# A change to a kernel

A Trainium2 kernel in raw Bass. Each change is traced through the code before it is run; then its result is given, and at the end why.

## The inputs

From the reference program:

~~~python
kernel_name = 'mk_lm_tower_d1_tok_ids512_r4_a945ba'
~~~

The reference program's inputs, by name, type and shape:

~~~text
x: int32 [16, 128]
mask_BS_f1_0: float32 [16, 128]
fside_BS_emb: float32 [16, 128]
L0_tok_pos: float32 [128, 128]
L0_tok_g1: float32 [128]
L0_tok_b1: float32 [128]
L0_tok_conv_w: float32 [3, 128, 256]
L0_tok_conv_b: float32 [256]
L0_tok_g2: float32 [128]
L0_tok_b2: float32 [128]
L0_attn_Wq: float32 [128, 128]
L0_attn_Wk: float32 [128, 128]
L0_attn_Wv: float32 [128, 128]
L0_ffn_Wr: float32 [128, 16]
L0_ffn_br: float32 [16]
L0_ffn_W1: float32 [16, 128, 256]
L0_ffn_b1: float32 [16, 256]
L0_ffn_W2: float32 [16, 256, 128]
L0_ffn_b2: float32 [16, 128]
~~~

## The kernel

This version passes the check below.

~~~python
from contextlib import ExitStack
import concourse.bass as bass
from concourse import mybir
F32 = mybir.dt.float32
BF16 = mybir.dt.bfloat16
I32 = mybir.dt.int32
U32 = mybir.dt.uint32
ALU = mybir.AluOpType
ACT = mybir.ActivationFunctionType
AX_X = mybir.AxisListType.X
P = 128
LN_EPS = 1e-5
Q_THRESH = K_THRESH = 0.25
V_THRESH = 0.3
MASK_THRESH = 0.1
TOPK_FLOOR = 1e-9
TOPK = 2
RSQRT_SEED = float(0x5F3759DF)
ROW = 132
ROW_PLACE = 128
def tower_kernel(nc, x, emb, pos, g1, b1, conv_w, conv_b, g2, b2, Wq, Wk, Wv, Wr, br, W1, fb1, W2, fb2, out):
    SEQS, L = x.shape
    ROWS_EMB, D = emb.shape
    TAPS = conv_w.shape[0]
    EXPERTS, _, HID = W1.shape
    assert L == P and D == P and HID == 2 * P
    T = SEQS * L
    GS = 4
    GROUPS = SEQS // GS
    N = GS * L
    PAD = TAPS - 1
    REGION = T + P
    DUMMY = EXPERTS * REGION
    SLOTS = DUMMY + P
    FULL = TOPK * T // P
    TILES = FULL + EXPERTS
    U = 16
    assert TILES % U == 0
    NOWHERE = 1 << 20
    slots = nc.dram_tensor("slots", [SLOTS, ROW], F32).ap()
    parts = nc.dram_tensor("parts", [TOPK * T, D], F32).ap()
    with ExitStack() as ctx:
        def sb(name, shape, dt=F32):
            return ctx.enter_context(nc.sbuf_tensor(name, shape, dt))
        def sem(name):
            return ctx.enter_context(nc.semaphore(name))
        bank = [ctx.enter_context(nc.psum_tensor(f"bank{i}", [P, 512], F32)) for i in range(8)]
        ids_i = sb("ids_i", [SEQS, L], I32)
        ids_f = sb("ids_f", [SEQS, 4, L])
        ids_b = sb("ids_b", [SEQS, L], BF16)
        emb_sb = sb("emb_sb", [ROWS_EMB, D])
        pos_sb = sb("pos_sb", [P, D])
        rows4 = sb("rows4", [4, P])
        cols4 = sb("cols4", [P, 4])
        convw_sb = sb("convw_sb", [P, TAPS, 2 * D])
        wqkv = sb("wqkv", [P, 3, D])
        wqkvT = sb("wqkvT", [P, 3, D])
        g2_bc = sb("g2_bc", [P, D])
        b2_bc = sb("b2_bc", [P, D])
        wr_sb = sb("wr_sb", [P, EXPERTS])
        br_row = sb("br_row", [1, EXPERTS])
        ones_row = sb("ones_row", [1, P])
        w1_sb = sb("w1_sb", [P, EXPERTS, HID])
        w2_sb = sb("w2_sb", [P, EXPERTS, 2, D])
        fb1_bc = sb("fb1_bc", [P, EXPERTS, HID])
        fb2_bc = sb("fb2_bc", [P, EXPERTS, D])
        ident = sb("ident", [P, P])
        ident_b = sb("ident_b", [P, P], BF16)
        ones_b = sb("ones_b", [P, P], BF16)
        before_b = sb("before_b", [P, P], BF16)
        causal = sb("causal", [P, P])
        part_id = sb("part_id", [P, 1])
        expert_id = sb("expert_id", [P, EXPERTS])
        region_at = sb("region_at", [P, EXPERTS])
        tile_id = sb("tile_id", [P, FULL])
        zero_rows = sb("zero_rows", [P, ROW])
        onehot = sb("onehot", [ROWS_EMB, GROUPS, N])
        work_a = sb("work_a", [P, GROUPS, N])
        work_b = sb("work_b", [P, GROUPS, N])
        work_c = sb("work_c", [P, GROUPS, N])
        work_d = sb("work_d", [P, GROUPS, N])
        x1T = sb("x1T", [P, GROUPS, GS, PAD + L])
        h0 = sb("h0", [P, GROUPS, N])
        h1 = sb("h1", [P, GROUPS, N])
        spike_q = sb("spike_q", [P, GROUPS, N], BF16)
        spike_k = sb("spike_k", [P, GROUPS, N], BF16)
        spike_v = sb("spike_v", [P, GROUPS, N], BF16)
        routed = sb("routed", [P, GROUPS, N], BF16)
        stage = sb("stage", [P, TOPK, GROUPS, GS, ROW])
        LNS = 4
        stats = sb("stats", [P, LNS, GROUPS, GS, 6])
        mean_var = sb("mean_var", [P, LNS * GROUPS, GS, 2])
        rs_work = sb("rs_work", [P, 10, LNS * GROUPS, GS])
        logits = sb("logits", [P, GROUPS * GS, EXPERTS])
        top8 = sb("top8", [P, GROUPS * GS, 8])
        top8_at = sb("top8_at", [P, GROUPS * GS, 8], U32)
        chosen = sb("chosen", [P, GROUPS, TOPK, GS * EXPERTS])
        chosen_b = sb("chosen_b", [P, GROUPS, GS * EXPERTS], BF16)
        group_sum = sb("group_sum", [P, GROUPS, EXPERTS])
        chosen_sum = sb("chosen_sum", [P, GROUPS + 1, EXPERTS], BF16)
        rank_of = sb("rank_of", [P, GROUPS, TOPK, GS * EXPERTS])
        slot_f = sb("slot_f", [P, GROUPS, TOPK * GS])
        slot_of = sb("slot_of", [P, GROUPS, TOPK, GS], I32)
        shifted = sb("shifted", [P, GROUPS * GS, EXPERTS])
        exps = sb("exps", [P, GROUPS * GS, EXPERTS])
        top_shifted = sb("top_shifted", [P, GROUPS * GS, TOPK])
        top_exps = sb("top_exps", [P, GROUPS * GS, TOPK])
        top_probs = sb("top_probs", [P, GROUPS * GS, TOPK])
        w_work = sb("w_work", [P, 5, GROUPS * GS])
        w_top = sb("w_top", [P, GROUPS * GS, TOPK])
        count_i = sb("count_i", [P, EXPERTS], I32)
        tiles_i = sb("tiles_i", [P, EXPERTS], I32)
        tiles_f = sb("tiles_f", [P, EXPERTS])
        zeros_e = sb("zeros_e", [P, EXPERTS])
        tiles_upto = sb("tiles_upto", [P, EXPERTS])
        skip_rows = sb("skip_rows", [P, EXPERTS])
        done_before = sb("done_before", [P, FULL, EXPERTS])
        skipped = sb("skipped", [P, FULL, EXPERTS])
        tile_expert = sb("tile_expert", [P, FULL])
        tile_w = sb("tile_w", [P, FULL], I32)
        tile_skip = sb("tile_skip", [P, FULL])
        tile_row_f = sb("tile_row_f", [P, FULL])
        tile_row = sb("tile_row", [P, FULL], I32)
        tail_row = sb("tail_row", [P, EXPERTS], I32)
        xt = sb("xt", [P, U, ROW])
        xtT = sb("xtT", [P, 2, P])
        hid = sb("hid", [P, 2, HID])
        act_h = sb("act_h", [P, 2, HID])
        act_hT = sb("act_hT", [P, 2, HID])
        y_sb = work_a[:].rearrange("p g (s d) -> p (g s) d", d=D)
        ids_in, emb_in, rows_in, conv_in, qkv_in = map(sem, ("ids_in", "emb_in", "rows_in", "conv_in", "qkv_in"))
        gb2_in, router_in, w1_in, w2_in, fb_in = map(sem, ("gb2_in", "router_in", "w1_in", "w2_in", "fb_in"))
        consts_ready = sem("consts_ready")
        pool_chain, dve_chain = sem("pool_chain"), sem("dve_chain")
        ids_ready, ids_spread, onehot_ready = map(sem, ("ids_ready", "ids_spread", "onehot_ready"))
        cols_psum, cols_ready, qkvT_psum, qkvT_ready = map(sem, ("cols_psum", "cols_ready", "qkvT_psum", "qkvT_ready"))
        x0_psum, x0_used = sem("x0_psum"), sem("x0_used")
        stats_ready = [sem(f"stats{i}_ready") for i in range(LNS)]
        ln_ready = [sem(f"ln{i}_ready") for i in range(LNS)]
        normed = [sem(f"normed{i}") for i in range(LNS)]
        xhatT_psum, x1T_ready, convg_psum, conva_psum = map(sem, ("xhatT_psum", "x1T_ready", "convg_psum", "conva_psum"))
        tanh_ready, a_ready, glu_ready, z_psum, scaled_ready, h0_ready = map(
            sem, ("tanh_ready", "a_ready", "glu_ready", "z_psum", "scaled_ready", "h0_ready"))
        xaT_psum, xaT_ready, qkv_psum, spikes_ready = map(sem, ("xaT_psum", "xaT_ready", "qkv_psum", "spikes_ready"))
        score_psum, routed_ready, attn_psum, h1_ready = map(sem, ("score_psum", "routed_ready", "attn_psum", "h1_ready"))
        xfT_psum, xfT_ready, logits_psum = map(sem, ("xfT_psum", "xfT_ready", "logits_psum"))
        logits_ready, shifted_ready, exp_ready, chosen_ready, rank_psum, slots_ready = map(
            sem, ("logits_ready", "shifted_ready", "exp_ready", "chosen_ready", "rank_psum", "slots_ready"))
        count_psum, count_ready, table_ready = map(sem, ("count_psum", "count_ready", "table_ready"))
        staged = sem("staged")
        rows_out, zeros_out, dummy_out = map(sem, ("rows_out", "zeros_out", "dummy_out"))
        xt_in = [sem(f"xt_in{i}") for i in range(U)]
        placed = [sem(f"placed{i}") for i in range(U)]
        t_xT_psum, t_xT, t_h_psum, t_h, t_act, t_actT_psum, t_actT, t_y_psum, t_y = map(
            sem, ("t_xT_psum", "t_xT", "t_h_psum", "t_h", "t_act", "t_actT_psum", "t_actT", "t_y_psum", "t_y"))
        parts_in = [sem(f"parts_in{g}") for g in range(GROUPS)]
        base_ready, stored = sem("base_ready"), sem("stored")
        scaled_y, y_out = [sem(f"scaled_y{g}") for g in range(GROUPS)], [sem(f"y_out{g}") for g in range(GROUPS)]
        def blocks(ap, s):
            return ap[:, s * P:(s + 1) * P]
        def by_seq(ap, n=P):
            return ap.rearrange("p (s n) -> p s n", n=n)
        EARLY = dict(x0=-2, weights=4, stats0=1, rsqrt0=3, ln0=5, xhatT=7, x1T=8, convg=9, conva=13, tanh=10, a=18)
        STAGES = dict(x1=13.5, glu=15, z=16, stats1=17, rsqrt1=17.1, ln1=19, scale=20, h0=20.5, stats2=21, rsqrt2=21.1, ln2=23, xaT=27, xaTout=27.2, qkv=28, spikes=29, score=31, mask=32, attn=33.5, h1out=33.7, stats3=34, rsqrt3=34.1, ln3=38, copy=43, xfT=38.5, xfTout=39, logits=39.5, logitsout=39.7, choose=41, rank=47, slot=49, scatter=53)
        EARLY_PERIOD, PERIOD = 13, 16
        def front(**program):
            order = [(start + EARLY_PERIOD * g, g, stage) for stage, start in EARLY.items() for g in range(GROUPS)]
            order += [(start + PERIOD * g, g, stage) for stage, start in STAGES.items() for g in range(GROUPS)]
            for _, g, stage in sorted(order):
                if stage in program:
                    program[stage](g)
        def norm_at(which, g):
            return slice(which * GROUPS + g, which * GROUPS + g + 1)
        def rsqrt(dve, link, at):
            v, y, y2, h, q, z, a, b = (rs_work[:, i, at, :] for i in range(8))
            link(dve.tensor_scalar(v, mean_var[:, at, :, 1], LN_EPS, None, ALU.add))
            link(dve.tensor_scalar(y.bitcast(I32), v.bitcast(I32), -0.5, RSQRT_SEED, ALU.mult, ALU.add))
            link(dve.tensor_tensor(y2, y, y, ALU.mult))
            link(dve.tensor_tensor(h, y2, v, ALU.mult))
            link(dve.scalar_tensor_tensor(out=q, in0=h, scalar=-10 / 3, in1=h, op0=ALU.add, op1=ALU.mult))
            link(dve.scalar_tensor_tensor(out=z, in0=q, scalar=5.0, in1=y, op0=ALU.add, op1=ALU.mult))
            link(dve.scalar_tensor_tensor(out=a, in0=z, scalar=-0.5 * 0.375 ** 3, in1=v, op0=ALU.mult, op1=ALU.mult))
            link(dve.tensor_tensor(b, a, z, ALU.mult))
            link(dve.scalar_tensor_tensor(out=rs_work[:, 8, at, :], in0=b, scalar=1.5 * 0.375, in1=z, op0=ALU.add,
                                          op1=ALU.mult))
            return dve.scalar_tensor_tensor(out=rs_work[:, 9, at, :], in0=mean_var[:, at, :, 0], scalar=-1.0,
                                            in1=rs_work[:, 8, at, :], op0=ALU.mult, op1=ALU.mult)
        def rsqrt_pool(pool, link, at):
            var, mean = mean_var[:, at, :, 1], mean_var[:, at, :, 0]
            v, y, y2, h, q, z, a, b, rstd, shift = (rs_work[:, i, at, :] for i in range(10))
            link(pool.tensor_scalar(v, var, LN_EPS, None, ALU.add))
            link(pool.tensor_scalar(y.bitcast(I32), v.bitcast(I32), -0.5, RSQRT_SEED, ALU.mult, ALU.add))
            link(pool.tensor_tensor(y2, y, y, ALU.mult))
            link(pool.tensor_tensor(h, y2, v, ALU.mult))
            link(pool.tensor_scalar(q, h, -10 / 3, None, ALU.add))
            link(pool.tensor_tensor(a, q, h, ALU.mult))
            link(pool.tensor_scalar(b, a, 5.0, None, ALU.add))
            link(pool.tensor_tensor(z, b, y, ALU.mult))
            link(pool.tensor_tensor(y2, z, z, ALU.mult))
            link(pool.tensor_tensor(h, y2, v, ALU.mult))
            link(pool.tensor_scalar(q, h, -0.5 * 0.375 ** 3, 1.5 * 0.375, ALU.mult, ALU.add))
            link(pool.tensor_tensor(rstd, q, z, ALU.mult))
            link(pool.tensor_tensor(a, mean, rstd, ALU.mult))
            return pool.tensor_scalar(shift, a, -1.0, None, ALU.mult)
        TILE_STEPS = dict(load_expert=0, turn_x=0, evacuate_x=0, first=1, add_b1=1, gelu=2, turn_act=3,
                          evacuate_act=3, second=4, add_b2=4)
        def experts(**program):
            for step in range(TILES + max(TILE_STEPS.values())):
                for name, run in program.items():
                    if 0 <= step - TILE_STEPS[name] < TILES:
                        run(step - TILE_STEPS[name])
        def experts_of(eng):
            of = {}
            def load_expert(j):
                if j < FULL:
                    e = eng.value_load(tile_w[0:1, j:j + 1], min_val=0, max_val=EXPERTS - 1)
                    of[j] = bass.ds(e, 1)
                else:
                    of[j] = slice(j - FULL, j - FULL + 1)
            return load_expert, of.__getitem__
        def flat(ap):
            return ap.rearrange("p o n -> p (o n)")
        work = dict(xhat=work_b, tanh=work_c, a=work_d, glu=work_a, zhat=work_b, scaled=work_c, xa=work_a, xaT=work_b, xfT=work_d)
        def zero_fill(eng, e):
            n = eng.value_load(count_i[0:1, e:e + 1], min_val=0, max_val=T)
            eng.dma_start(slots[bass.ds(n + e * REGION, P), :], zero_rows[:]).then_inc(zeros_out, 16)
        block = ctx.enter_context(nc.Block())
        @block.sync
        def _(sp):
            sp.dma_start(ids_i[:], x).then_inc(ids_in, 16)
            sp.dma_start(emb_sb[:], emb).then_inc(emb_in, 16)
            sp.dma_start(pos_sb[:], pos).then_inc(emb_in, 16)
            for i, row in enumerate((g1, b1, conv_b[0:D], conv_b[D:2 * D])):
                sp.dma_start(rows4[i:i + 1, :], row.rearrange("(o n) -> o n", o=1)).then_inc(rows_in, 16)
            sp.dma_start(convw_sb[:], conv_w.rearrange("w i o -> i w o")).then_inc(conv_in, 16)
            for i, w in enumerate((Wq, Wk, Wv)):
                sp.dma_start(wqkv[:, i, :], w).then_inc(qkv_in, 16)
            sp.dma_start(g2_bc[:], g2.partition_broadcast(P)).then_inc(gb2_in, 16)
            sp.dma_start(b2_bc[:], b2.partition_broadcast(P)).then_inc(gb2_in, 16)
            sp.dma_start(wr_sb[:], Wr).then_inc(router_in, 16)
            sp.dma_start(br_row[:], br.rearrange("(o n) -> o n", o=1)).then_inc(router_in, 16)
            sp.dma_start(w1_sb[:], W1.rearrange("e d h -> d e h")).then_inc(w1_in, 16)
            sp.dma_start(w2_sb[:], W2.rearrange("e (c p) d -> p e c d", p=P)).then_inc(w2_in, 16)
            sp.dma_start(fb1_bc[:].rearrange("p e h -> p (e h)"),
                         fb1.rearrange("e h -> (e h)").partition_broadcast(P)).then_inc(fb_in, 16)
            sp.dma_start(fb2_bc[:].rearrange("p e d -> p (e d)"),
                         fb2.rearrange("e d -> (e d)").partition_broadcast(P)).then_inc(fb_in, 16)
            sp.wait_ge(consts_ready, 2)
            sp.dma_start(slots[DUMMY:DUMMY + P, :], zero_rows[:]).then_inc(dummy_out, 16)
            sp.wait_ge(count_ready, 1)
            for e in range(EXPERTS // 2):
                zero_fill(sp, e)
            sp.wait_ge(table_ready, 1)
            sp.wait_ge(dummy_out, 16)
            sp.wait_ge(rows_out, 16 * TOPK * SEQS)
            for j in range(TILES):
                u = j % U
                if j < FULL:
                    row = sp.value_load(tile_row[0:1, j:j + 1], min_val=0, max_val=DUMMY)
                else:
                    row = sp.value_load(tail_row[0:1, j - FULL:j - FULL + 1], min_val=0, max_val=DUMMY - P)
                if j == FULL:
                    sp.wait_ge(zeros_out, 16 * EXPERTS)
                if j >= U:
                    sp.wait_ge(placed[u], 16 * (j // U))
                sp.dma_start(xt[:, u, :], slots[bass.ds(row, P), :]).then_inc(xt_in[u], 16)
            for u in range(U):
                sp.wait_ge(placed[u], 16 * (TILES // U))
            both = parts.rearrange("(k b p) d -> k p b d", k=TOPK, p=P)
            for g in range(GROUPS):
                for k, buf in enumerate((work_a, work_b)):
                    sp.dma_start(by_seq(buf[:, g, :]), both[k, :, g * GS:(g + 1) * GS, :]).then_inc(parts_in[g], 16)
            tokens = out.rearrange("b t d -> t b d")
            for g in range(GROUPS):
                sp.wait_ge(y_out[g], 1)
                sp.dma_start(tokens[:, g * GS:(g + 1) * GS, :],
                             by_seq((work_c, work_b)[g % 2][:, g, :])).then_inc(stored, 16)
            sp.wait_ge(stored, 16 * GROUPS)
        @block.gpsimd
        def _(pool):
            done = [0]
            def link(ins):
                done[0] += 1
                ins.then_inc(pool_chain, 1)
                pool.wait_ge(pool_chain, done[0])
            link(pool.memset(ident[:], 0.0))
            pool.iota(part_id[:], pattern=[[0, 1]], base=0, channel_multiplier=1, allow_small_or_imprecise_dtypes=True)
            link(pool.affine_select(out=ident[:], in_=ident[:], compare_op=ALU.not_equal, fill=1.0, base=0,
                                    pattern=[[-1, P]], channel_multiplier=1))
            pool.tensor_copy(ident_b[:], ident[:]).then_inc(consts_ready, 1)
            pool.memset(x1T[:, :, :, 0:PAD], 0.0)
            pool.memset(ones_b[:], 1.0)
            pool.memset(ones_row[:], 1.0)
            pool.memset(zero_rows[:], 0.0)
            pool.memset(zeros_e[:], 0.0)
            pool.memset(causal[:], 1.0)
            pool.memset(stage[:, :, :, :, D:], 0.0)
            link(pool.memset(chosen_sum[:, 0, :], 0.0))
            pool.affine_select(out=causal[:], in_=causal[:], compare_op=ALU.is_ge, fill=0.0, base=0,
                               pattern=[[1, P]], channel_multiplier=-1)
            pool.affine_select(out=before_b[:], in_=ones_b[:], compare_op=ALU.is_gt, fill=0.0, base=0,
                               pattern=[[1, P]], channel_multiplier=-1)
            pool.iota(expert_id[:], pattern=[[1, EXPERTS]], base=0, channel_multiplier=0,
                      allow_small_or_imprecise_dtypes=True)
            pool.iota(region_at[:], pattern=[[REGION, EXPERTS]], base=0, channel_multiplier=0,
                      allow_small_or_imprecise_dtypes=True)
            pool.iota(tile_id[:], pattern=[[1, FULL]], base=0, channel_multiplier=0,
                      allow_small_or_imprecise_dtypes=True)
            for k in range(TOPK):
                pool.iota(stage[:, k, :, :, ROW_PLACE:ROW_PLACE + 1].bitcast(I32), pattern=[[N, GROUPS], [P, GS], [0, 1]],
                          base=k * T, channel_multiplier=1)
            pool.memset(zero_rows[:, ROW_PLACE:ROW_PLACE + 1].bitcast(I32), NOWHERE).then_inc(consts_ready, 1)
            pool.wait_ge(consts_ready, 2)
            def rsqrt_x0(g):
                if g >= 1:
                    pool.wait_ge(stats_ready[0], g + 1)
                    rsqrt_pool(pool, link, norm_at(0, g)).then_inc(ln_ready[0], 1)
            def scale_g2(g):
                if g == 0:
                    pool.wait_ge(gb2_in, 32)
                pool.wait_ge(normed[1], g + 1)
                pool.tensor_tensor(by_seq(work["scaled"][:, g, :]), by_seq(work["zhat"][:, g, :]),
                                   g2_bc[:].unsqueeze(1).broadcast_to([P, GS, D]), ALU.mult).then_inc(scaled_ready, 1)
            def scatter_rows(g):
                pool.wait_ge(staged, g + 1)
                pool.wait_ge(slots_ready, g + 1)
                for s in range(GS):
                    for k in range(TOPK):
                        pool.indirect_dma_start(
                            out=slots, out_offset=bass.IndirectOffsetOnAxis(
                                ap=slot_of[:, g, k, s:s + 1].bitcast(U32), axis=0),
                            in_=stage[:, k, g, s, :], in_offset=None).then_inc(rows_out, 16)
            front(rsqrt0=rsqrt_x0, scale=scale_g2, scatter=scatter_rows)
            last_place = pool.to_reg(TOPK * T - 1)
            for j in range(TILES):
                u = j % U
                pool.wait_ge(t_y, j + 1)
                pool.indirect_dma_start(
                    out=parts, out_offset=bass.IndirectOffsetOnAxis(ap=xt[:, u, ROW_PLACE:ROW_PLACE + 1].bitcast(U32), axis=0),
                    in_=y_sb[:, u, :], in_offset=None, bounds_check=last_place,
                    oob_is_err=False).then_inc(placed[u], 16)
            pool.wait_ge(base_ready, 1)
            for g in range(1, GROUPS, 2):
                pool.wait_ge(scaled_y[g], 1)
                link(pool.tensor_tensor(work_a[:, g, :], work_d[:, g, :], h0[:, g, :], ALU.add))
                pool.tensor_tensor(work_b[:, g, :], work_a[:, g, :], work_c[:, g, :], ALU.add).then_inc(y_out[g], 1)
        @block.scalar
        def _(act):
            def weights(g):
                if g == 0:
                    act.wait_ge(cols_psum, 1)
                    act.activation(cols4[:, 0:2], bank[7][:, 0:2], ACT.Copy)
                    act.activation(cols4[:, 2:4], bank[7][:, 2:4], ACT.Copy, scale=0.5).then_inc(cols_ready, 1)
                    act.wait_ge(qkvT_psum, 1)
                    act.activation(wqkvT[:].rearrange("p w n -> p (w n)"), bank[6][:, 0:3 * D],
                                   ACT.Copy).then_inc(qkvT_ready, 1)
                    act.wait_ge(cols_ready, 1)
            def normalise(g, which, src, dst):
                act.wait_ge(ln_ready[which], g + 1)
                at = which * GROUPS + g
                for s in range(GS):
                    last = act.activation(dst[s], src[s], ACT.Identity, scale=rs_work[:, 8, at, s:s + 1],
                                          bias=rs_work[:, 9, at, s:s + 1])
                last.then_inc(normed[which], 1)
            def parts_of(buf, g):
                return [blocks(buf[:, g, :], s) for s in range(GS)]
            def norm_x0(g):
                normalise(g, 0, [blocks(bank[0], s) for s in range(GS)], parts_of(work["xhat"], g))
            def evacuate_x1T(g):
                act.wait_ge(xhatT_psum, g + 1)
                act.activation(x1T[:, g, :, PAD:], by_seq(bank[0][:]), ACT.Identity, scale=cols4[:, 0:1],
                               bias=cols4[:, 1:2]).then_inc(x1T_ready, 1)
            def gate_tanh(g):
                act.wait_ge(convg_psum, g + 1)
                act.activation(work["tanh"][:, g, :], bank[2][:], ACT.Tanh, scale=0.5,
                               bias=cols4[:, 3:4]).then_inc(tanh_ready, 1)
            def gate_a(g):
                act.wait_ge(conva_psum, g + 1)
                act.activation(work["a"][:, g, :], bank[3][:], ACT.Identity, scale=0.5,
                               bias=cols4[:, 2:3]).then_inc(a_ready, 1)
            def norm_z(g):
                normalise(g, 1, [blocks(bank[1], s) for s in range(GS)], parts_of(work["zhat"], g))
            def norm_h0(g):
                normalise(g, 2, parts_of(h0, g), parts_of(work["xa"], g))
            def evacuate_xaT(g):
                act.wait_ge(xaT_psum, g + 1)
                act.activation(work["xaT"][:, g, :], bank[1][:], ACT.Copy).then_inc(xaT_ready, 1)
            def evacuate_h1(g):
                act.wait_ge(attn_psum, g + 1)
                act.activation(h1[:, g, :], bank[4][:], ACT.Copy).then_inc(h1_ready, 1)
            def norm_h1(g):
                normalise(g, 3, parts_of(h1, g), [stage[:, 0, g, s, 0:D] for s in range(GS)])
            def copy_rows(g):
                act.wait_ge(normed[3], g + 1)
                act.activation(stage[:, 1, g, :, 0:D], stage[:, 0, g, :, 0:D], ACT.Copy).then_inc(staged, 1)
            def evacuate_xfT(g):
                act.wait_ge(xfT_psum, g + 1)
                act.activation(work["xfT"][:, g, :], bank[6][:], ACT.Copy).then_inc(xfT_ready, 1)
            def copy_logits(g):
                act.wait_ge(logits_psum, g + 1)
                act.activation(logits[:, g * GS:(g + 1) * GS, :].rearrange("p s e -> p (s e)"),
                               bank[7][:, 0:GS * EXPERTS], ACT.Copy).then_inc(logits_ready, 1)
            front(weights=weights, ln0=norm_x0, x1T=evacuate_x1T, tanh=gate_tanh, a=gate_a, logitsout=copy_logits, ln1=norm_z, ln2=norm_h0, xaTout=evacuate_xaT, h1out=evacuate_h1, ln3=norm_h1,
                  copy=copy_rows, xfTout=evacuate_xfT)
            act.wait_ge(shifted_ready, 1)
            act.activation(exps[:], shifted[:], ACT.Exp)
            act.activation(top_exps[:], top_shifted[:], ACT.Exp).then_inc(exp_ready, 1)
            act.wait_ge(count_ready, 1)
            for e in range(EXPERTS // 2, EXPERTS):
                zero_fill(act, e)
            def evacuate_x(j):
                b = j % 2
                act.wait_ge(t_xT_psum, j + 1)
                act.activation(xtT[:, b, :], bank[b][:, 0:P], ACT.Copy).then_inc(t_xT, 1)
            def gelu(j):
                b = j % 2
                act.wait_ge(t_h, j + 1)
                act.activation(act_h[:, b, :], hid[:, b, :], ACT.Gelu).then_inc(t_act, 1)
            def evacuate_act(j):
                b = j % 2
                act.wait_ge(t_actT_psum, j + 1)
                act.activation(act_hT[:, b, :], bank[4 + b][:, 0:HID], ACT.Copy).then_inc(t_actT, 1)
            experts(evacuate_x=evacuate_x, evacuate_act=evacuate_act, gelu=gelu)
            act.wait_ge(base_ready, 1)
            for g in range(1, GROUPS, 2):
                act.wait_ge(parts_in[g], 32)
                for s in range(GS):
                    act.activation(blocks(work_d[:, g, :], s), blocks(work_a[:, g, :], s), ACT.Identity,
                                   scale=w_top[:, g * GS + s, 0:1])
                    last = act.activation(blocks(work_c[:, g, :], s), blocks(work_b[:, g, :], s), ACT.Identity,
                                          scale=w_top[:, g * GS + s, 1:2])
                last.then_inc(scaled_y[g], 1)
        @block.vector
        def _(dve):
            done = [0]
            def link(ins):
                done[0] += 1
                ins.then_inc(dve_chain, 1)
                dve.wait_ge(dve_chain, done[0])
            dve.wait_ge(ids_in, 16)
            link(dve.tensor_scalar(ids_f[:, 0, :], ids_i[:], 0.0, float(ROWS_EMB), ALU.is_lt, ALU.mult))
            link(dve.tensor_tensor(ids_f[:, 1, :], ids_f[:, 0, :], ids_i[:], ALU.add))
            dve.tensor_scalar(ids_b[:], ids_f[:, 1, :], 0.0, float(ROWS_EMB - 1), ALU.max,
                              ALU.min).then_inc(ids_ready, 1)
            dve.wait_ge(consts_ready, 1)
            for g in range(GROUPS):
                dve.wait_ge(ids_spread, g + 1)
                dve.tensor_scalar(onehot[:, g, :], bank[2 + g][0:ROWS_EMB, :], part_id[0:ROWS_EMB, :], None,
                                  ALU.is_equal).then_inc(onehot_ready, 1)
            def layer_stats(g, which, src):
                for s in range(GS):
                    last = dve.bn_stats(stats[:, which, g, s, :], blocks(src, s))
                link(last)
                for s in range(GS):
                    last = dve.bn_aggr(mean_var[:, which * GROUPS + g, s, :], stats[:, which, g, s, :])
                last.then_inc(stats_ready[which], 1)
            def scale_and_shift(which, g):
                dve.wait_ge(stats_ready[which], g + 1)
                rsqrt(dve, link, norm_at(which, g)).then_inc(ln_ready[which], 1)
            def stats_x0(g):
                if g == 1:
                    dve.wait_ge(consts_ready, 2)
                dve.wait_ge(x0_psum, g + 1)
                layer_stats(g, 0, bank[0])
            def rsqrt_x0(g):
                if g == 0:
                    scale_and_shift(0, g)
            def glu(g):
                dve.wait_ge(tanh_ready, g + 1)
                dve.wait_ge(a_ready, g + 1)
                dve.scalar_tensor_tensor(out=work["glu"][:, g, :], in0=work["tanh"][:, g, :], scalar=1.0,
                                         in1=work["a"][:, g, :], op0=ALU.add, op1=ALU.mult).then_inc(glu_ready, 1)
            def stats_z(g):
                dve.wait_ge(z_psum, g + 1)
                layer_stats(g, 1, bank[1])
            def rsqrt_z(g):
                scale_and_shift(1, g)
            def make_h0(g):
                dve.wait_ge(scaled_ready, g + 1)
                dve.tensor_tensor(by_seq(h0[:, g, :]), by_seq(work["scaled"][:, g, :]),
                                  b2_bc[:].unsqueeze(1).broadcast_to([P, GS, D]), ALU.add).then_inc(h0_ready, 1)
            def stats_h0(g):
                dve.wait_ge(h0_ready, g + 1)
                layer_stats(g, 2, h0[:, g, :])
            def rsqrt_h0(g):
                scale_and_shift(2, g)
            def spikes(g):
                dve.wait_ge(qkv_psum, g + 1)
                dve.tensor_scalar(spike_q[:, g, :], bank[4][:], Q_THRESH, None, ALU.is_ge)
                dve.tensor_scalar(spike_k[:, g, :], bank[5][:], K_THRESH, None, ALU.is_ge)
                dve.tensor_scalar(spike_v[:, g, :], bank[6][:], V_THRESH, None, ALU.is_ge).then_inc(spikes_ready, 1)
            def route_mask(g):
                dve.wait_ge(score_psum, g + 1)
                dve.scalar_tensor_tensor(out=by_seq(routed[:, g, :]), in0=by_seq(bank[5][:]), scalar=MASK_THRESH,
                                         in1=causal[:].unsqueeze(1).broadcast_to([P, GS, P]), op0=ALU.is_gt,
                                         op1=ALU.mult).then_inc(routed_ready, 1)
            def stats_h1(g):
                dve.wait_ge(h1_ready, g + 1)
                layer_stats(g, 3, h1[:, g, :])
            def rsqrt_h1(g):
                scale_and_shift(3, g)
            def by_expert(ap):
                return ap.rearrange("p (s e) -> p s e", e=EXPERTS)
            def choose(g):
                dve.wait_ge(logits_ready, g + 1)
                seqs = slice(g * GS, (g + 1) * GS)
                for s in range(g * GS, (g + 1) * GS):
                    last = dve.max(top8[:, s, :], logits[:, s, :])
                link(last)
                for s in range(g * GS, (g + 1) * GS):
                    last = dve.max_index(top8_at[:, s, :], top8[:, s, :], logits[:, s, :])
                link(last)
                both = [P, TOPK, GS, EXPERTS]
                link(dve.tensor_tensor(chosen[:, g, :, :].rearrange("p k (s e) -> p k s e", e=EXPERTS),
                                       expert_id[:].unsqueeze(1).unsqueeze(1).broadcast_to(both),
                                       top8_at[:, seqs, 0:TOPK].rearrange("p s k -> p k s").unsqueeze(3)
                                       .broadcast_to(both), ALU.is_equal))
                dve.tensor_tensor(chosen_b[:, g, :], chosen[:, g, 0, :], chosen[:, g, 1, :],
                                  ALU.add).then_inc(chosen_ready, 1)
                dve.wait_ge(chosen_ready, 2 * g + 1)
                counts = chosen_b[:, g, :].rearrange("p (s e) -> p e s", e=EXPERTS)
                link(dve.tensor_reduce(group_sum[:, g, :], counts, AX_X, ALU.add))
                dve.tensor_tensor(chosen_sum[:, g + 1, :], group_sum[:, g, :], chosen_sum[:, g, :],
                                  ALU.add).then_inc(chosen_ready, 1)
            def slots_of(g):
                dve.wait_ge(rank_psum, g + 1)
                link(dve.tensor_tensor(rank_of[:, g, :, :], chosen[:, g, :, :],
                                       bank[7][:, 64:64 + GS * EXPERTS].unsqueeze(1)
                                       .broadcast_to([P, TOPK, GS * EXPERTS]), ALU.mult))
                link(dve.tensor_reduce(slot_f[:, g, :], rank_of[:, g, :, :].rearrange("p k (s e) -> p (k s) e", e=EXPERTS),
                                       AX_X, ALU.add))
                dve.tensor_copy(slot_of[:, g, :, :].rearrange("p k s -> p (k s)"),
                                slot_f[:, g, :]).then_inc(slots_ready, 1)
            front(stats0=stats_x0, rsqrt0=rsqrt_x0, glu=glu, stats1=stats_z, rsqrt1=rsqrt_z, h0=make_h0,
                  stats2=stats_h0, rsqrt2=rsqrt_h0, spikes=spikes, mask=route_mask, stats3=stats_h1, rsqrt3=rsqrt_h1, choose=choose, slot=slots_of)
            dve.wait_ge(count_psum, 1)
            dve.tensor_copy(count_i[:], bank[7][:, 128:128 + EXPERTS]).then_inc(count_ready, 1)
            dve.wait_ge(count_ready, 1)
            link(dve.tensor_scalar(tiles_i[:], count_i[:], P.bit_length() - 1, None, ALU.logical_shift_right))
            link(dve.tensor_copy(tiles_f[:], tiles_i[:]))
            dve.tensor_scalar(skip_rows[:], tiles_f[:], -float(P), float(REGION), ALU.mult, ALU.add)
            dve.scalar_tensor_tensor(out=tail_row[:], in0=tiles_f[:], scalar=float(P), in1=region_at[:], op0=ALU.mult,
                                     op1=ALU.add)
            link(dve.tensor_tensor_scan(tiles_upto[:], tiles_f[:], zeros_e[:], 0.0, ALU.add, ALU.add))
            every = [P, FULL, EXPERTS]
            link(dve.tensor_tensor(done_before[:], tile_id[:].unsqueeze(2).broadcast_to(every),
                                   tiles_upto[:].unsqueeze(1).broadcast_to(every), ALU.is_ge))
            dve.tensor_tensor(skipped[:], done_before[:], skip_rows[:].unsqueeze(1).broadcast_to(every), ALU.mult)
            link(dve.tensor_reduce(tile_expert[:], done_before[:], AX_X, ALU.add))
            link(dve.tensor_reduce(tile_skip[:], skipped[:], AX_X, ALU.add))
            dve.tensor_scalar(tile_w[:], tile_expert[:], float(EXPERTS - 1), None, ALU.min)
            link(dve.scalar_tensor_tensor(out=tile_row_f[:], in0=tile_id[:], scalar=float(P), in1=tile_skip[:],
                                          op0=ALU.mult, op1=ALU.add))
            dve.tensor_scalar(tile_row[:], tile_row_f[:], float(DUMMY), None, ALU.min).then_inc(table_ready, 1)
            largest = top8[:, :, 0:1]
            dve.tensor_tensor(shifted[:], logits[:], largest.broadcast_to([P, GROUPS * GS, EXPERTS]), ALU.subtract)
            dve.tensor_tensor(top_shifted[:], top8[:, :, 0:TOPK], largest.broadcast_to([P, GROUPS * GS, TOPK]),
                              ALU.subtract).then_inc(shifted_ready, 1)
            dve.wait_ge(h1_ready, GROUPS)
            for g in range(GROUPS):
                last = dve.tensor_tensor(by_seq(h0[:, g, :]), by_seq(h1[:, g, :]), stage[:, 0, g, :, 0:D], ALU.add)
            link(last)
            dve.wait_ge(exp_ready, 1)
            link(dve.tensor_reduce(w_work[:, 0, :], exps[:], AX_X, ALU.add))
            link(dve.reciprocal(w_work[:, 1, :], w_work[:, 0, :]))
            link(dve.tensor_tensor(top_probs[:], top_exps[:],
                                   w_work[:, 1, :].unsqueeze(2).broadcast_to([P, GROUPS * GS, TOPK]), ALU.mult))
            link(dve.tensor_tensor(w_work[:, 2, :], top_probs[:, :, 0], top_probs[:, :, 1], ALU.add))
            link(dve.tensor_scalar(w_work[:, 3, :], w_work[:, 2, :], TOPK_FLOOR, None, ALU.max))
            link(dve.reciprocal(w_work[:, 4, :], w_work[:, 3, :]))
            dve.tensor_tensor(w_top[:], top_probs[:],
                                   w_work[:, 4, :].unsqueeze(2).broadcast_to([P, GROUPS * GS, TOPK]),
                                   ALU.mult).then_inc(base_ready, 1)
            dve.wait_ge(table_ready, 1)
            dve.wait_ge(fb_in, 32)
            load_expert, expert_of = experts_of(dve)
            def add_b1(j):
                b = j % 2
                dve.wait_ge(t_h_psum, j + 1)
                dve.tensor_tensor(hid[:, b, :], bank[2 + b][:, 0:HID], flat(fb1_bc[:, expert_of(j), :]),
                                  ALU.add).then_inc(t_h, 1)
            def add_b2(j):
                u, b = j % U, j % 2
                dve.wait_ge(t_y_psum, j + 1)
                dve.tensor_tensor(y_sb[:, u, :], bank[6 + b][:, 0:D], flat(fb2_bc[:, expert_of(j), :]),
                                  ALU.add).then_inc(t_y, 1)
            experts(load_expert=load_expert, add_b2=add_b2, add_b1=add_b1)
            dve.wait_ge(base_ready, 1)
            for g in range(0, GROUPS, 2):
                dve.wait_ge(parts_in[g], 32)
                for s in range(GS):
                    last = dve.scalar_tensor_tensor(
                        out=blocks(work_d[:, g, :], s), in0=blocks(work_a[:, g, :], s), scalar=w_top[:, g * GS + s, 0:1],
                        in1=blocks(h0[:, g, :], s), op0=ALU.mult, op1=ALU.add)
                link(last)
                for s in range(GS):
                    last = dve.scalar_tensor_tensor(
                        out=blocks(work_c[:, g, :], s), in0=blocks(work_b[:, g, :], s), scalar=w_top[:, g * GS + s, 1:2],
                        in1=blocks(work_d[:, g, :], s), op0=ALU.mult, op1=ALU.add)
                last.then_inc(y_out[g], 1)
        @block.tensor
        def _(pe):
            pe.wait_ge(consts_ready, 1)
            pe.wait_ge(ids_ready, 1)
            for g in range(GROUPS):
                for s in range(GS):
                    b = g * GS + s
                    last = pe.matmul(blocks(bank[2 + g][0:ROWS_EMB, :], s),
                                     ident_b[0:SEQS, b:b + 1].broadcast_to([SEQS, ROWS_EMB]), ids_b[:],
                                     start=True, stop=True)
                last.then_inc(ids_spread, 1)
            def weights(g):
                if g == 0:
                    pe.wait_ge(onehot_ready, GROUPS)
                    pe.wait_ge(rows_in, 64)
                    pe.transpose(bank[7][:, 0:4], rows4[:], ident[0:4, 0:4]).then_inc(cols_psum, 1)
                    pe.wait_ge(qkv_in, 48)
                    for i in range(3):
                        last = pe.transpose(bank[6][:, i * D:(i + 1) * D], wqkv[:, i, :], ident[:])
                    last.then_inc(qkvT_psum, 1)
                    pe.wait_ge(consts_ready, 2)
            def turn(dst, src):
                for s in range(GS):
                    last = pe.transpose(blocks(dst, s), src[s], ident[:])
                return last
            def parts_of(buf, g):
                return [blocks(buf[:, g, :], s) for s in range(GS)]
            def lookup(g):
                if g == 0:
                    pe.wait_ge(emb_in, 32)
                if g >= 1:
                    pe.wait_ge(x1T_ready, g)
                pe.matmul(by_seq(bank[0][:]), ident[:], pos_sb[:].unsqueeze(1).broadcast_to([P, GS, D]),
                          start=True, stop=False)
                pe.wait_ge(onehot_ready, g + 1)
                for s in range(GS):
                    last = pe.matmul(blocks(bank[0], s), blocks(onehot[:, g, :], s), emb_sb[:], start=False,
                                     stop=(s == GS - 1))
                last.then_inc(x0_psum, 1)
            def turn_xhat(g):
                pe.wait_ge(normed[0], g + 1)
                turn(bank[0], parts_of(work["xhat"], g)).then_inc(xhatT_psum, 1)
            def conv(half, g, free, full):
                if g == 0:
                    pe.wait_ge(conv_in, 16)
                pe.wait_ge(x1T_ready, g + 1)
                if g >= 1:
                    pe.wait_ge(free, g)
                acc = bank[3 - half]
                for w in range(TAPS):
                    last = pe.matmul(by_seq(acc[:]), convw_sb[:, w, half * D:(half + 1) * D],
                                     x1T[:, g, :, w:w + L], start=(w == 0), stop=(w == TAPS - 1))
                last.then_inc(full, 1)
            def conv_gate(g):
                conv(1, g, tanh_ready, convg_psum)
            def conv_a(g):
                conv(0, g, a_ready, conva_psum)
            def add_x1(g):
                pe.wait_ge(x1T_ready, g + 1)
                if g >= 1:
                    pe.wait_ge(xaT_ready, g)
                for s in range(GS):
                    pe.matmul(blocks(bank[1], s), x1T[:, g, s, PAD:], ident[:], start=(s == 0), stop=False)
            def add_glu(g):
                pe.wait_ge(glu_ready, g + 1)
                for s in range(GS):
                    last = pe.matmul(blocks(bank[1], s), blocks(work["glu"][:, g, :], s), ident[:], start=False,
                                     stop=(s == GS - 1))
                last.then_inc(z_psum, 1)
            def turn_xa(g):
                pe.wait_ge(normed[2], g + 1)
                turn(bank[1], parts_of(work["xa"], g)).then_inc(xaT_psum, 1)
            def project(g):
                if g == 0:
                    pe.wait_ge(qkvT_ready, 1)
                pe.wait_ge(xaT_ready, g + 1)
                if g >= 1:
                    pe.wait_ge(h1_ready, g)
                    pe.wait_ge(xfT_ready, g)
                xaT = work["xaT"][:, g, :]
                pe.matmul(bank[4][:], wqkvT[:, 0, :], xaT, start=True, stop=True)
                pe.matmul(bank[5][:], wqkvT[:, 1, :], xaT, start=True, stop=True)
                for s in range(GS):
                    last = pe.matmul(blocks(bank[6], s), blocks(xaT, s), wqkvT[:, 2, :], start=True, stop=True)
                last.then_inc(qkv_psum, 1)
            def score(g):
                pe.wait_ge(spikes_ready, g + 1)
                for s in range(GS):
                    last = pe.matmul(blocks(bank[5], s), blocks(spike_k[:, g, :], s), blocks(spike_q[:, g, :], s),
                                     start=True, stop=True)
                last.then_inc(score_psum, 1)
                pe.matmul(bank[4][:], ident[:], h0[:, g, :], start=True, stop=False)
            def attend(g):
                pe.wait_ge(routed_ready, g + 1)
                for s in range(GS):
                    last = pe.matmul(blocks(bank[4], s), blocks(routed[:, g, :], s), blocks(spike_v[:, g, :], s),
                                     start=False, stop=(s == GS - 1))
                last.then_inc(attn_psum, 1)
            def turn_xf(g):
                pe.wait_ge(normed[3], g + 1)
                turn(bank[6], [stage[:, 0, g, s, 0:D] for s in range(GS)]).then_inc(xfT_psum, 1)
            def router(g):
                if g == 0:
                    pe.wait_ge(router_in, 32)
                pe.wait_ge(xfT_ready, g + 1)
                if g >= 1:
                    pe.wait_ge(slots_ready, g)
                pe.matmul(bank[7][:, 0:GS * EXPERTS].rearrange("p (s e) -> p s e", e=EXPERTS), ones_row[:],
                          br_row[:].unsqueeze(1).broadcast_to([1, GS, EXPERTS]), start=True, stop=False)
                for s in range(GS):
                    last = pe.matmul(bank[7][:, s * EXPERTS:(s + 1) * EXPERTS], blocks(work["xfT"][:, g, :], s),
                                     wr_sb[:], start=False, stop=(s == GS - 1))
                last.then_inc(logits_psum, 1)
            def rank(g):
                pe.wait_ge(chosen_ready, 2 * g + 1)
                ranks = bank[7][:, 64:64 + GS * EXPERTS]
                pe.matmul(ranks.rearrange("p (s e) -> p s e", e=EXPERTS), ones_row[:],
                          region_at[0:1, :].unsqueeze(1).broadcast_to([1, GS, EXPERTS]), start=True, stop=False)
                pe.matmul(ranks, before_b[:], chosen_b[:, g, :], start=False, stop=False)
                for s in range(GS - 1):
                    behind = GS - 1 - s
                    pe.matmul(ranks[:, (s + 1) * EXPERTS:].rearrange("p (s e) -> p s e", e=EXPERTS), ones_b[:],
                              chosen_b[:, g, s * EXPERTS:(s + 1) * EXPERTS].unsqueeze(1)
                              .broadcast_to([P, behind, EXPERTS]), start=False, stop=False)
                pe.matmul(ranks.rearrange("p (s e) -> p s e", e=EXPERTS), ones_b[:],
                          chosen_sum[:, g, :].unsqueeze(1).broadcast_to([P, GS, EXPERTS]),
                          start=False, stop=True).then_inc(rank_psum, 1)
                if g == GROUPS - 1:
                    pe.wait_ge(slots_ready, GROUPS)
                    pe.matmul(bank[7][:, 128:128 + EXPERTS], ones_b[:], chosen_sum[:, GROUPS, :],
                              start=True, stop=True).then_inc(count_psum, 1)
            front(weights=weights, x0=lookup, xhatT=turn_xhat, convg=conv_gate, conva=conv_a, x1=add_x1, z=add_glu, xaT=turn_xa, qkv=project, score=score, attn=attend,
                  xfT=turn_xf, logits=router, rank=rank)
            pe.wait_ge(table_ready, 1)
            pe.wait_ge(w1_in, 16)
            pe.wait_ge(w2_in, 16)
            load_expert, expert_of = experts_of(pe)
            def turn_x(j):
                u, b = j % U, j % 2
                pe.wait_ge(xt_in[u], 16 * (j // U + 1))
                pe.transpose(bank[b][:, 0:P], xt[:, u, 0:D], ident[:]).then_inc(t_xT_psum, 1)
            def first(j):
                b = j % 2
                pe.wait_ge(t_xT, j + 1)
                pe.matmul(bank[2 + b][:, 0:HID], xtT[:, b, :], flat(w1_sb[:, expert_of(j), :]),
                          start=True, stop=True).then_inc(t_h_psum, 1)
            def turn_act(j):
                b = j % 2
                pe.wait_ge(t_act, j + 1)
                for c in range(2):
                    last = pe.transpose(bank[4 + b][:, c * P:(c + 1) * P], act_h[:, b, c * P:(c + 1) * P], ident[:])
                last.then_inc(t_actT_psum, 1)
            def second(j):
                b = j % 2
                pe.wait_ge(t_actT, j + 1)
                if j == TILES - 1:
                    pe.wait_ge(t_y, j - 1)
                for c in range(2):
                    last = pe.matmul(bank[6 + b][:, 0:D], act_hT[:, b, c * P:(c + 1) * P],
                                     flat(w2_sb[:, expert_of(j), c, :]), start=(c == 0), stop=(c == 1))
                last.then_inc(t_y_psum, 1)
            experts(load_expert=load_expert, turn_x=turn_x, turn_act=turn_act, second=second, first=first)
_INS = ["x", "fside_BS_emb", "L0_tok_pos", "L0_tok_g1", "L0_tok_b1", "L0_tok_conv_w", "L0_tok_conv_b", "L0_tok_g2",
        "L0_tok_b2", "L0_attn_Wq", "L0_attn_Wk", "L0_attn_Wv", "L0_ffn_Wr", "L0_ffn_br", "L0_ffn_W1", "L0_ffn_b1",
        "L0_ffn_W2", "L0_ffn_b2"]
def kernel(**inputs):
    import numpy as _np
    import concourse.bacc as _bacc
    from concourse import mybir as _mybir
    from concourse.bass_utils import run_bass_kernel_spmd as _run
    nc = _bacc.Bacc("TRN2", target_bir_lowering=False, num_devices=1)
    arrays, args = {}, []
    for name in _INS:
        a = _np.ascontiguousarray(inputs[name])
        arrays[f"in_{name}_dram"] = a
        args.append(nc.dram_tensor(f"in_{name}_dram", a.shape, _mybir.dt.from_np(a.dtype), kind="ExternalInput").ap())
    args.append(nc.dram_tensor("out_0_dram", (16, 128, 128), _mybir.dt.float32, kind="ExternalOutput").ap())
    tower_kernel(nc, *args)
    r = _run(nc, [arrays], core_ids=[0])
    return r.results[0]["out_0_dram"]
~~~

## The check

Each version is built for the chip and then run in the instruction-level simulator with its race detector on. The run must end, and the outputs must be finite and agree with the reference within bounds. A version can fail by a data race, a semaphore race, a deadlock, NaN or inf, wrong values, a read of memory that it has not written, or a refusal by the build. The simulator fills memory that was never written with NaN and refuses most reads of bytes that still belong to an earlier tile. The race detector takes semaphore waits and drains, with what follows from them, as order. Queue order serves between TensorE's matmuls and transposes, except in the row-tile case below; on another engine it does not order a compute instruction's write after an earlier compute instruction's read, whatever the distance. It also counts as data races, when nothing orders them, two engines on one PSUM bank and 32-partition quadrant, reads included; two matmuls from different row tiles of one tiling mode into one bank and quadrant; and two Pool instructions in which different Q7 cores both read or both write the same 16 partitions, the cores being counted from each operand's start partition. A wait on an engine's compute instruction covers its earlier compute instructions. Most reads of SBUF or PSUM bytes last written under another tensor's name are refused, padding included.

## Change 1, to the kernel above

~~~diff
--- before.py
+++ after.py
@@ -160,9 +160,9 @@
             return ap[:, s * P:(s + 1) * P]
         def by_seq(ap, n=P):
             return ap.rearrange("p (s n) -> p s n", n=n)
-        EARLY = dict(x0=-2, weights=4, stats0=1, rsqrt0=3, ln0=5, xhatT=7, x1T=8, convg=9, conva=13, tanh=10, a=18)
+        EARLY = dict(x0=0, weights=0.5, stats0=1, rsqrt0=2, ln0=3, xhatT=4, x1T=5, convg=7, conva=9, tanh=8, a=12)
         STAGES = dict(x1=13.5, glu=15, z=16, stats1=17, rsqrt1=17.1, ln1=19, scale=20, h0=20.5, stats2=21, rsqrt2=21.1, ln2=23, xaT=27, xaTout=27.2, qkv=28, spikes=29, score=31, mask=32, attn=33.5, h1out=33.7, stats3=34, rsqrt3=34.1, ln3=38, copy=43, xfT=38.5, xfTout=39, logits=39.5, logitsout=39.7, choose=41, rank=47, slot=49, scatter=53)
-        EARLY_PERIOD, PERIOD = 13, 16
+        EARLY_PERIOD, PERIOD = 6, 16
         def front(**program):
             order = [(start + EARLY_PERIOD * g, g, stage) for stage, start in EARLY.items() for g in range(GROUPS)]
             order += [(start + PERIOD * g, g, stage) for stage, start in STAGES.items() for g in range(GROUPS)]
@@ -384,7 +384,7 @@
                 normalise(g, 2, parts_of(h0, g), parts_of(work["xa"], g))
             def evacuate_xaT(g):
                 act.wait_ge(xaT_psum, g + 1)
-                act.activation(work["xaT"][:, g, :], bank[1][:], ACT.Copy).then_inc(xaT_ready, 1)
+                act.activation(work["xaT"][:, g, :], bank[0][:], ACT.Copy).then_inc(xaT_ready, 1)
             def evacuate_h1(g):
                 act.wait_ge(attn_psum, g + 1)
                 act.activation(h1[:, g, :], bank[4][:], ACT.Copy).then_inc(h1_ready, 1)
@@ -395,7 +395,7 @@
                 act.activation(stage[:, 1, g, :, 0:D], stage[:, 0, g, :, 0:D], ACT.Copy).then_inc(staged, 1)
             def evacuate_xfT(g):
                 act.wait_ge(xfT_psum, g + 1)
-                act.activation(work["xfT"][:, g, :], bank[6][:], ACT.Copy).then_inc(xfT_ready, 1)
+                act.activation(work["xfT"][:, g, :], bank[3][:], ACT.Copy).then_inc(xfT_ready, 1)
             def copy_logits(g):
                 act.wait_ge(logits_psum, g + 1)
                 act.activation(logits[:, g * GS:(g + 1) * GS, :].rearrange("p s e -> p (s e)"),
@@ -658,7 +658,7 @@
             def add_x1(g):
                 pe.wait_ge(x1T_ready, g + 1)
                 if g >= 1:
-                    pe.wait_ge(xaT_ready, g)
+                    pe.wait_ge(normed[1], g)
                 for s in range(GS):
                     pe.matmul(blocks(bank[1], s), x1T[:, g, s, PAD:], ident[:], start=(s == 0), stop=False)
             def add_glu(g):
@@ -669,14 +669,17 @@
                 last.then_inc(z_psum, 1)
             def turn_xa(g):
                 pe.wait_ge(normed[2], g + 1)
-                turn(bank[1], parts_of(work["xa"], g)).then_inc(xaT_psum, 1)
+                if g == 0:
+                    pe.wait_ge(x1T_ready, GROUPS)
+                else:
+                    pe.wait_ge(xaT_ready, g)
+                turn(bank[0], parts_of(work["xa"], g)).then_inc(xaT_psum, 1)
             def project(g):
                 if g == 0:
                     pe.wait_ge(qkvT_ready, 1)
                 pe.wait_ge(xaT_ready, g + 1)
                 if g >= 1:
                     pe.wait_ge(h1_ready, g)
-                    pe.wait_ge(xfT_ready, g)
                 xaT = work["xaT"][:, g, :]
                 pe.matmul(bank[4][:], wqkvT[:, 0, :], xaT, start=True, stop=True)
                 pe.matmul(bank[5][:], wqkvT[:, 1, :], xaT, start=True, stop=True)
@@ -698,7 +701,11 @@
                 last.then_inc(attn_psum, 1)
             def turn_xf(g):
                 pe.wait_ge(normed[3], g + 1)
-                turn(bank[6], [stage[:, 0, g, s, 0:D] for s in range(GS)]).then_inc(xfT_psum, 1)
+                if g == 0:
+                    pe.wait_ge(a_ready, GROUPS)
+                else:
+                    pe.wait_ge(xfT_ready, g)
+                turn(bank[3], [stage[:, 0, g, s, 0:D] for s in range(GS)]).then_inc(xfT_psum, 1)
             def router(g):
                 if g == 0:
                     pe.wait_ge(router_in, 32)
~~~

### Trace

1. The diff, hunk by hunk.
- `EARLY` and `EARLY_PERIOD`: new starts for x0, weights, stats0, rsqrt0, ln0, xhatT, x1T, convg, conva, tanh and a, with period 13 -> 6. Every engine's issue order changes.
- `evacuate_xaT`: reads `bank[0]` instead of `bank[1]`.
- `evacuate_xfT`: reads `bank[3]` instead of `bank[6]`.
- `add_x1`: waits `normed[1]` >= g instead of `xaT_ready` >= g before writing bank 1.
- `turn_xa`: writes bank 0; adds `x1T_ready` >= GROUPS (g = 0) or `xaT_ready` >= g.
- `project`: loses `xfT_ready` >= g; it writes banks 4, 5 and 6.
- `turn_xf`: writes bank 3; adds `a_ready` >= GROUPS (g = 0) or `xfT_ready` >= g.

2. Schedule. `SEQS` is 16 from the shape of `x`, so GROUPS = 4. `front` issues one globally sorted list, each engine taking its own stages. No cycle arises if every wait names a stage earlier in that list. Early starts by group:
- x0 0, 6, 12, 18; stats0 1, 7, 13, 19; rsqrt0 2, 8, 14, 20.
- ln0 3, 9, 15, 21; xhatT 4, 10, 16, 22; x1T 5, 11, 17, 23.
- convg 7, 13, 19, 25; tanh 8, 14, 20, 26; conva 9, 15, 21, 27; a 12, 18, 24, 30.

3. Does each early wait look backwards? `lookup(g)` needs `x1T_ready` >= g, and x1T(g-1) is at 6g-1 against 6g. `convg(g)` needs tanh(g-1), at 6g+2 against 6g+7. `conva(g)` needs a(g-1), at 6g+6 against 6g+9. `glu` at 15, 31, 47, 63 needs a(g) at 12, 18, 24, 30. All look backwards.

4. Do ties break this?
- At 16, PE issues z(0) before xhatT(2). z(0) needs glu(0) at 15, which needs a(0) at 12. Nothing there needs xhatT(2).
- At 20, Pool issues scale(0) before rsqrt0(3). scale needs ln1(0) at 19, which precedes ln0(3) at 21 on ACT.
- At 23, ACT issues ln2(0) before x1T(3). ln2(0) needs rsqrt2(0) at 21.1, whose chain is scale 20, h0 20.5, stats2 21.
- At 27, PE issues xaT(0) before conva(3). xaT(0) needs ln2(0) and x1T(3), both at 23, and x1T(3) needs only xhatT(3) at 22.

No cycle appears.

5. Does weights at 0.5 disturb the constants? PE runs x0(0), then `pe.wait_ge(onehot_ready, GROUPS)`. DVE produces all four one-hots before its `front`, so that is met. PE's `consts_ready` >= 2 still precedes convg(0) at 7, which covers the memset of the `x1T` padding. ACT's `cols_ready` wait precedes x1T(0) at 5, so `cols4` is written by then. DVE takes `consts_ready` >= 2 in stats0(1) at 7, before `causal` or `expert_id` is read.

6. Can `ln_ready[0]`, raised by both DVE and Pool, be met by the wrong increment? Pool's first needs `stats_ready[0]` >= 2, hence lookup(1), hence `x1T_ready` >= 1, hence ACT already past `ln_ready[0]` >= 1. Later Pool increments are in order. The semaphores newly waited on by PE (`normed[1]`, `x1T_ready`, `a_ready`, `xaT_ready`, `xfT_ready`) each have ACT as their sole incrementer and stay monotone. No ambiguous wait.

7. In `front`, bank 1 after the change holds only add_x1 and add_glu, read by `stats_z` on DVE and `norm_z` on ACT. Is `normed[1]` >= g enough for both readers? `norm_z(g-1)` starts after `ln_ready[1]` >= g, raised by DVE after `stats_ready[1]`, so the DVE reads have finished too. For g = 1, add_x1 at 29.5 waits for ln1(0) at 19; for g = 3, at 61.5, for ln1(2) at 51. The `start=(s == 0)` matmul clears the bank's written-bits and the rest overwrite clear columns or accumulate, as the Trainium skill's PSUM page describes. Nothing else opens a group in that bank meanwhile. Closed.

8. Bank 0. The last early use is x1T(3), read by ACT. Could `turn_xa(0)` at 27 overwrite live x0 or xhat data? `pe.wait_ge(x1T_ready, GROUPS)` needs four increments, so x1T(3) has been read. It follows `xhatT_psum`, `normed[0]` and the DVE statistics, covering every earlier bank-0 reader. x0(3) at 18 and xhatT(3) at 22 precede 27 on PE, so no later PE write returns to x0. For g = 1..3, `xaT_ready` >= g releases the bank after the previous evacuation. The ACT read waits `xaT_psum` and names bank 0, matching the writer.

9. Bank 3. DVE reads its one-hot spread before `onehot_ready`, waited on in weights. conva runs at 9, 15, 21, 27; ACT reads at a. `turn_xf(0)` at 38.5 waits `a_ready` >= 4, so a(3) at 30 has completed and conva(3) precedes on PE. Groups 1 to 3 wait `xfT_ready` >= g. `evacuate_xfT` at 39 + 16g reads bank 3 after `xfT_psum`. Writer and reader agree.

10. Does dropping `xfT_ready` expose bank 6 in `project`? Its only readers in `front` are now the `wqkvT` copy, covered by `qkvT_ready` for g = 0, and `spikes`, covered by `spikes_ready` in `score(g-1)`, which PE has passed. Banks 4 and 5: `h1_ready` >= g follows `attn_psum`, itself after `routed_ready`, so ACT's bank-4 read and DVE's bank-5 reads are finished. The removed wait guarded only the old xfT tenant.

11. SBUF reuse under the shorter lead:
- Each work buffer is sliced by group.
- `work_b` zhat follows z_psum, which follows PE's xhat reads; xaT follows Pool's read of zhat through `scaled_ready` and `ln_ready[2]`.
- `work_c` scaled waits `normed[1]`, after glu's read.
- `work_d` xfT is written long after glu has read a, through `ln_ready[1]`.
- `work_a` xa follows add_glu through `z_psum`.

No edge there rested on the altered waits.

12. Expert tail: `turn_x(0)` writes bank 0 after `project(3)` waited `xaT_ready` >= 4. `turn_x(1)` writes bank 1 after `normed[2]` >= 4, later on ACT than norm_z(3). `first` writes banks 2 and 3 after router(3) waited `xfT_ready` >= 4, which follows the tanh and a reads on ACT. `second` writes bank 6 after `spikes_ready` >= 4. All covered.

13. Weighing: no fault was found. The riskiest new access is `turn(bank[0], ...)` in `turn_xa(0)`, issued while the x0 groups have only just drained; `pe.wait_ge(x1T_ready, GROUPS)` closes it, and x1T(3) lies ahead of it in the global order. The forecast is a pass.

Verdict before the run: it passes the check (chance of passing: 94 in 100).

### Result

The version passed the check.

## Why change 1 passed

A near version deadlocked:

~~~text
DeadlockException: Deadlock detected!
simulate(): machine quiescent with 69 timeline(s) still parked — deadlock:
  core 0 I-1287: parked on SemWait { wait: SyncWait { sync_type: semaphore, id: 134, ant_name: Some("xhatT_psum"), wait_mode: sem_ge_imm, wait_value: Some(1), wait_reg: None }, receive_overhead_ns: 8 }
  core 0 I-1913: parked on SemWait { wait: SyncWait { sync_type: semaphore, id: 120, ant_name: Some("x0_psum"), wait_mode: sem_ge_imm, wait_value: Some(2), wait_reg: None }, receive_overhead_ns: 7 }
[cut]
~~~

From that version to this one:

~~~diff
--- before.py
+++ after.py
@@ -161,5 +161,5 @@
         def by_seq(ap, n=P):
             return ap.rearrange("p (s n) -> p s n", n=n)
-        EARLY = dict(x0=-2, weights=4, stats0=1, rsqrt0=3, ln0=5, xhatT=7, x1T=8, convg=9, conva=13, tanh=10, a=18)
+        EARLY = dict(x0=0, weights=0.5, stats0=1, rsqrt0=2, ln0=3, xhatT=4, x1T=5, convg=7, conva=9, tanh=8, a=12)
         STAGES = dict(x1=13.5, glu=15, z=16, stats1=17, rsqrt1=17.1, ln1=19, scale=20, h0=20.5, stats2=21, rsqrt2=21.1, ln2=23, xaT=27, xaTout=27.2, qkv=28, spikes=29, score=31, mask=32, attn=33.5, h1out=33.7, stats3=34, rsqrt3=34.1, ln3=38, copy=43, xfT=38.5, xfTout=39, logits=39.5, logitsout=39.7, choose=41, rank=47, slot=49, scatter=53)
         EARLY_PERIOD, PERIOD = 6, 16
~~~

The deciding place is the order of `lookup` against the release of bank 0. `lookup(g)` waits `pe.wait_ge(x1T_ready, g)`, and that count comes from `evacuate_x1T(g-1)` on ACT, fed by `turn_xhat(g-1)` on PE itself. So PE's list must hold xhatT(g-1) before x0(g). The new `EARLY` line does this: with period 6, xhatT(0) is at 4, x1T(0) at 5 and x0(1) at 6, and the same spacing repeats for every group.

The near version kept `x0=-2`, `xhatT=7`, `x1T=8` with `EARLY_PERIOD` 6. There x0(1) falls at 4, after weights(0) at 4 and before xhatT(0) at 7. PE parks on `x1T_ready` >= 1, so xhatT(0) is never issued. ACT's `evacuate_x1T(0)` parks on `xhatT_psum` >= 1 and DVE's `stats_x0(1)` on `x0_psum` >= 2, which are the two waits printed; PE's own entry is likely in the cut part. In the passing kernel the same offsets were safe because period 13 put x0(1) at 11.

The rule comes from the code: each engine runs its sorted list in order, so nothing that a wait's producer needs from the waiting engine may stand behind the wait. The moved banks hold through `pe.wait_ge(x1T_ready, GROUPS)` and `pe.wait_ge(a_ready, GROUPS)`.

The trace in hindsight. The forecast was right. Step 3 decided it: "x1T(g-1) is at 6g-1 against 6g" is exactly the ordering that the near version broke, and recounting gives 5 against 6, 11 against 12 and 17 against 18. Steps 7 to 10 correctly close the moved banks 0 and 3, the lighter wait on bank 1 and the wait dropped in `project`. Step 1 is false in two details that change nothing: `stats0` keeps its start of 1, so only the shorter period moves its later groups, and the sync engine, which takes no part in `front`, keeps its issue order. Step 13 names `turn_xa(0)` as the riskiest access, while the near version failed at the order counted in step 3. Step 12 leaves out bank 7, which `second` also writes; its last reader, the copy into `count_i`, precedes `table_ready`, on which PE waits. It also leaves out banks 4 and 5, which `turn_act` writes: `routed_ready` >= 4 in `attend(3)` covers DVE's reads, and `normed[3]` >= 4 in `turn_xf(3)` follows ACT's `evacuate_h1(3)`. The pass settles the tie cases of step 4 for the simulator; a chip run is not run.

To carry over. When a software-pipelined list sorted by start and period is compressed, recompute for every group that what each wait's producer needs from the waiting engine comes before the wait; shortening the period without the offsets can put a buffer's next use ahead of its release.
